# A change to a kernel

A Trainium2 kernel in Tile for eight cores. Each change is traced through the code before it is run; then its result is given, and at the end why.

## The inputs

From the reference program:

~~~python
kernel_name = 'mk_adaln_ffn_d1_seqx_r8_a5725b'
~~~

The reference program's inputs, by name, type and shape, before any split over the cores:

~~~text
x: bfloat16 [32, 128, 128]
cond_1024: bfloat16 [32, 128]
L0_cond_Wx: bfloat16 [128, 512]
L0_cond_Wh: bfloat16 [128, 512]
L0_cond_b: bfloat16 [512]
L0_ffn_norm_weight: bfloat16 [128]
L0_ffn_router_w: bfloat16 [8, 128]
L0_ffn_sw1: bfloat16 [128, 512]
L0_ffn_sb1: bfloat16 [512]
L0_ffn_sw2: bfloat16 [512, 128]
L0_ffn_sb2: bfloat16 [128]
L0_ffn_ew1: bfloat16 [8, 128, 512]
L0_ffn_eb1: bfloat16 [8, 512]
L0_ffn_ew2: bfloat16 [8, 512, 128]
L0_ffn_eb2: bfloat16 [8, 128]
~~~

## The kernel

This version passes the check below.

~~~python
import numpy as np
import concourse.bass as bass
from concourse import mybir
from concourse.masks import make_identity
from concourse.libnrt import PhysicalAddress, get_dma_mask_from_physical, logical_to_physical_core_id
ACT = mybir.ActivationFunctionType
ALU = mybir.AluOpType
F32, BF16, F16, I32 = mybir.dt.float32, mybir.dt.bfloat16, mybir.dt.float16, mybir.dt.int32
B, T = 4, 128
K = 8
HB = 4
TOL = 2.0 ** -9
E, H, D, C = 8, 512, 128, 4
BOTH_ACT = (1, 3, 6)
R2 = 32 + E + 1
WARM, SPIN, KEEP = 13, 44, 44
class Op:
    def __init__(self, prio, cost, emit, deps=(), take=(), give=(), after=0, order=()):
        (self.eng, self.cost), = cost.items()
        self.prio, self.emit, self.deps, self.order = prio, emit, list(deps), list(order)
        self.take, self.give, self.after = take, give, after
LAT = {"DVE": {"DVE": 127, "ACT": 128, "PE": 176, "Pool": 155}, "ACT": {"DVE": 152, "ACT": 140, "PE": 176, "Pool": 155},
       "PE": {"DVE": 196, "ACT": 197, "PE": 0, "Pool": 200}, "Pool": {"DVE": 150, "ACT": 150, "PE": 150, "Pool": 100}}
def arrange(ops, slots):
    free, slots, end, todo, t, out, back = {}, dict(slots), {}, sorted(ops, key=lambda o: o.prio), 0, [], []
    while todo:
        for rel in [r for r in back if r[0] <= t]:
            back.remove(rel)
            slots[rel[1]] += 1
        nxt, pick = [r[0] for r in back], None
        for op in todo:
            if any(d not in end for d in op.deps) or any(d not in end for d in op.order):
                continue
            at = max([op.after, free.get(op.eng, 0)] + [end[d] + LAT[d.eng][op.eng] for d in op.deps])
            if at > t:
                nxt.append(at)
            elif all(slots[p] >= 1 for p in op.take):
                pick = op
                break
        if pick is None:
            t = min(n for n in nxt if n > t)
            continue
        for p in pick.take:
            slots[p] -= 1
        end[pick] = free[pick.eng] = t + pick.cost
        for p in pick.give:
            back.append((end[pick] + 180, p))
        out.append(pick)
        todo.remove(pick)
    return out
def input_shard_spec():
    cores = ("core_a", "core_b", "hbm")
    return {"x": (cores, None, None), "cond_1024": (cores, None)}
def kernel(tc, ins, outs):
    nc = tc.nc
    x, out = ins["x"], outs[0]
    pe, act, dve, pool, sp = nc.tensor, nc.scalar, nc.vector, nc.gpsimd, nc.sync
    with tc.sbuf_pool(name="const", bufs=1) as cp, \
            tc.sbuf_pool(name="work", bufs=2) as wp, \
            tc.sbuf_pool(name="h1p", bufs=HB) as hp, \
            tc.psum_pool(name="pb", bufs=6) as pb, \
            tc.psum_pool(name="pm", bufs=2) as pm:
        act.preload_act_table_set("sigmoid_and_others")
        xr = cp.tile([128, 2, 2, D], BF16, name="xr")
        xf = x[:, :, :].flatten().rearrange("(a p f) -> p a f", a=2, p=128)
        sp.dma_start(out=xr[:].rearrange("p a j d -> p a (j d)"), in_=xf)
        wx = cp.tile([128, 512], BF16, name="wx")
        sp.dma_start(out=wx[:], in_=ins["L0_cond_Wx"][:, :])
        wh = cp.tile([128, 512], BF16, name="wh")
        sp.dma_start(out=wh[:], in_=ins["L0_cond_Wh"][:, :])
        brow = cp.tile([128, 128], BF16, name="brow")
        sel = cp.tile([128, 4, T], BF16, name="sel_t")
        zero = cp.tile([128, 128], BF16, name="zero")
        pool.memset(zero[:], 0.0)
        pool.memset(brow[:], 0.0)
        pool.memset(sel[:], 0.0)
        for r, slot in enumerate((0, 1, 3, 2)):
            pool.memset(sel[32 * r:32 * r + 1, slot, :], 2.0 if slot == 2 else 1.0)
        act.dma_start(out=brow[0:128:32, :], in_=ins["L0_cond_b"][:].rearrange("(g d) -> g d", g=4))
        cond = cp.tile([128, B], BF16, name="cond")
        act.dma_start(out=cond[:], in_=ins["cond_1024"][:, :].rearrange("b d -> d b"))
        ident = cp.tile([128, 128], BF16, name="identity")
        make_identity(nc, ident[:])
        w1 = cp.tile([128, E + 1, H], BF16, name="w1")
        sp.dma_start(out=w1[:, 0:E, :], in_=ins["L0_ffn_ew1"][:, :, :].rearrange("e d h -> d e h"))
        sp.dma_start(out=w1[:, E, :], in_=ins["L0_ffn_sw1"][:, :])
        w2 = cp.tile([128, E + 1, C, D], BF16, name="w2")
        sp.dma_start(out=w2[:, 0:E], in_=ins["L0_ffn_ew2"][:, :, :].rearrange("e (p c) o -> p e c o", c=C))
        sp.dma_start(out=w2[:, E], in_=ins["L0_ffn_sw2"][:, :].rearrange("(p c) o -> p c o", c=C))
        b1b = cp.tile([128, E + 1, C], BF16, name="b1b")
        sp.dma_start(out=b1b[:, 0:E], in_=ins["L0_ffn_eb1"][:, :].rearrange("e (p c) -> p e c", c=C))
        sp.dma_start(out=b1b[:, E], in_=ins["L0_ffn_sb1"][:].rearrange("(p c) -> p c", c=C))
        b2 = cp.tile([R2, D], BF16, name="b2")
        pool.memset(b2[:], 0.0)
        for at in (0, 32):
            sp.dma_start(out=b2[at:at + E, :], in_=ins["L0_ffn_eb2"][:, :])
            sp.dma_start(out=b2[at + E:at + E + 1, :], in_=ins["L0_ffn_sb2"][:].rearrange("(a o) -> a o", a=1))
        rw = cp.tile([E, D], BF16, name="rw")
        sp.dma_start(out=rw[:], in_=ins["L0_ffn_router_w"][:, :])
        nwb = cp.tile([128, 1], BF16, name="nwb")
        sp.dma_start(out=nwb[:], in_=ins["L0_ffn_norm_weight"][:].rearrange("(p a) -> p a", a=1))
        wxg = cp.tile([128, 128], BF16, name="wxg")
        whg = cp.tile([128, 128], BF16, name="whg")
        whn = cp.tile([128, 512], BF16, name="whn")
        wxs = [wx[:, 0:128], wx[:, 128:256], wxg[:], wx[:, 256:384]]
        whs = [wh[:, 0:128], wh[:, 128:256], whg[:], wh[:, 256:384]]
        whm = [whn[:, 0:128], whn[:, 128:256], whn[:, 384:512], whn[:, 256:384]]
        xT = cp.tile([128, B, T], BF16, name="xT")
        hs = [cp.tile([128, B, T + 1], F16, name=f"hs{u}") for u in range(2)]
        pool.memset(hs[0][:], 0.0)
        bank = [pb.tile([128, 4, T], F32, name="bank", tag="z") for b in range(B)]
        spare = pb.tile([128, 128], F32, name="spare", tag="z")
        def spin():
            pe.matmul(spare[:], zero[:], zero[:], start=True, stop=True, skip_group_check=True)
        def bias(b):
            pe.matmul(bank[b][:], brow[:], sel[:], start=True, stop=False, skip_group_check=True)
        with tc.manual_schedule(engines={mybir.EngineType.PE, mybir.EngineType.DVE}):
            for n in range(WARM):
                spin()
            for a in range(2):
                xps = pm.tile([128, 2, 128], BF16, name="xps", tag="m")
                for j in range(2):
                    pe.transpose(xps[:, j, :], xr[:, a, j, :], ident[:])
                dst = xT[:, 2 * a:2 * a + 2, :].rearrange("d b (q j) -> d j (b q)", j=2)
                if a == 0:
                    dve.tensor_copy(dst, xps[:])
                else:
                    act.copy(dst, xps[:])
            bias(0)
            dve.tensor_scalar(wxg[:], wx[:, 384:512], 2.0, None, ALU.mult)
            dve.tensor_copy(hs[0][:, :, 0], cond[:])
            dve.tensor_scalar(whg[:], wh[:, 384:512], 2.0, None, ALU.mult)
            for b in range(B):
                for g in (0, 1, 3, 2):
                    pe.matmul(bank[b][:, g, :], wxs[g], xT[:, b, :], start=False, stop=False, skip_group_check=True)
                for g, w in ((0, whs[0]), (1, whs[1]), (3, whs[3]), (2, wh[:, 384:512]), (2, wh[:, 384:512])):
                    pe.matmul(bank[b][:, g, 0:1], w, hs[0][:, b, 0:1], start=False, stop=True, skip_group_check=True)
                if b < B - 1:
                    bias(b + 1)
            dve.tensor_scalar(whn[:, 0:384], wh[:, 0:384], -1.0, None, ALU.mult)
            dve.tensor_scalar(whn[:, 384:512], wh[:, 384:512], -2.0, None, ALU.mult)
        pool.tensor_copy(hs[1][:, :, 0], hs[0][:, :, 0])
        def sweep_ops(k, b, prio, prev):
            old, new = hs[k % 2], hs[(k + 1) % 2]
            bk, dt, q = bank[b], F16, {}
            def gates():
                q["gt"] = wp.tile([128, 4, T], dt, name=f"gt{b}", tag=f"gt{b}{dt}")
                act.activation(q["gt"][:], bk[:], ACT.Sigmoid)
            def take_old():
                n = 1 if k == 0 else T
                for g in range(4):
                    pe.matmul(bk[:, g, 0:n], whm[g], old[:, b, 0:n], start=False, stop=True, skip_group_check=True)
            def inp():
                q["u"] = wp.tile([128, T], F32, name=f"u{b}")
                dve.scalar_tensor_tensor(q["u"][:], q["gt"][:, 2, :], 0.5, q["gt"][:, 0, :], ALU.subtract, ALU.mult)
            def cell():
                q["cc"] = wp.tile([128, T], F32, name=f"cc{b}")
                dve.tensor_tensor_scan(q["cc"][:], q["gt"][:, 1, :], q["u"][:], 0.0, ALU.mult, ALU.add)
            def tanh():
                q["th"] = wp.tile([128, T], dt, name=f"th{b}", tag=f"th{b}{dt}")
                act.activation(q["th"][:], q["cc"][:], ACT.Tanh, scale=2.0)
            def hid():
                dve.tensor_tensor(new[:, b, 1:T + 1], q["gt"][:, 3, :], q["th"][:], ALU.mult)
            def add_new():
                for g in range(4):
                    pe.matmul(bk[:, g, :], whs[g], new[:, b, 0:T], start=False, stop=True, skip_group_check=True)
            last = k + 1 == K
            o1 = Op(prio, {"ACT": 478}, gates, prev, give=("z",) if last else (), after=0 if k or b == 0 else 420 + 560 * b)
            o2 = Op(prio, {"DVE": 202}, inp, [o1])
            o3 = Op(prio, {"DVE": 316}, cell, [o2])
            o4 = Op(prio, {"ACT": 200}, tanh, [o3])
            o5 = Op(prio, {"DVE": 135}, hid, [o4])
            if last and b == 1:
                idle = [Op(99, {"PE": 66}, spin, [o5], give=("z",) if n + 1 == KEEP else ()) for n in range(KEEP)]
                for p, n in zip(idle, idle[1:]):
                    n.deps.append(p)
                return [o1, o2, o3, o4, o5] + idle, [o5]
            if last:
                return [o1, o2, o3, o4, o5], [o5]
            o6 = Op(prio, {"PE": 110 if k == 0 else 270}, take_old, [o1])
            o7 = Op(prio, {"PE": 270}, add_new, [o5, o6])
            return [o1, o2, o6, o3, o4, o5, o7], [o7]
        hfin, hlast = hs[K % 2], hs[(K - 1) % 2]
        rT = cp.tile([128, E], BF16, name="rT")
        b1 = cp.tile([128, E + 1, C], F32, name="b1")
        pool.tensor_copy(b1[:], b1b[:])
        nb1 = cp.tile([128, E + 1, C], F32, name="nb1")
        pool.tensor_scalar(nb1[:], b1b[:], -1.0, None, ALU.mult)
        b1z = cp.tile([128, E + 1, 2, 64], BF16, name="b1z")
        pool.memset(b1z[:], 0.0)
        for e in range(E + 1):
            if e not in BOTH_ACT:
                pool.tensor_copy(b1z[:, e, :, e:e + 33:32], b1b[:, e, 2:4].unsqueeze(2).broadcast_to([128, 2, 2]))
        b2s = cp.tile([R2, D], F32, name="b2s")
        b2w = cp.tile([128, D], BF16, name="b2w")
        pool.memset(b2w[:], 0.0)
        wides = [cp.tile([128, 2, 128], BF16, name=f"wide{a}") for a in range(2)]
        wide = []
        for a in range(2):
            pool.memset(wides[a][:], 0.0)
            wide.append(wides[a][:, :, 0:64].rearrange("p j (a b) -> p j a b", a=2))
            pool.memset(wide[a][:, :, :, E:E + 1], 1.0)
        def bias_ops(prio, after):
            q = {}
            def f_mm():
                q["c"] = pm.tile([R2, D], F32, name="corr", tag="m")
                todo = [(e, c) for e in range(E + 1) for c in range(2) if e not in BOTH_ACT]
                for e, c in todo:
                    pe.matmul(q["c"][:], b1z[:, e, c, 0:R2], w2[:, e, 2 + c, :], start=(e, c) == todo[0],
                              stop=(e, c) == todo[-1])
            def f_sum():
                dve.tensor_tensor(b2s[:], q["c"][:], b2[:], ALU.add)
            def f_hi():
                dve.tensor_copy(b2w[0:R2], b2s[:])
            def f_lo():
                dve.tensor_tensor(b2w[32:R2], b2s[32:R2], b2w[32:R2], ALU.subtract)
            def f_rps():
                q["r"] = pm.tile([128, E], BF16, name="rps", tag="m")
                pe.transpose(q["r"][:], rw[:], ident[0:E, 0:E])
            def f_rT():
                dve.tensor_copy(rT[:], q["r"][:])
            r = Op(prio, {"PE": 10}, f_rps, take=("m",), after=after)
            r2 = Op(prio, {"DVE": 70}, f_rT, [r], give=("m",))
            a = Op(prio, {"PE": 800}, f_mm, take=("m",), after=after)
            b = Op(prio, {"DVE": 200}, f_sum, [a], give=("m",))
            c = Op(prio, {"DVE": 130}, f_hi, [b])
            return [r, r2, a, b, c, Op(prio, {"DVE": 200}, f_lo, [c])]
        nws = cp.tile([128, 1], F32, name="nws")
        pool.tensor_scalar(nws[:], nwb[:], float(np.sqrt(128.0)), None, ALU.mult)
        ones = cp.tile([128, 128], BF16, name="ones")
        pool.memset(ones[:], 1.0)
        mhalf = cp.tile([128, 2], F32, name="mhalf")
        pool.memset(mhalf[:], -0.5)
        ones16 = cp.tile([128, 1], F16, name="ones16")
        pool.memset(ones16[:], 1.0)
        W = [2 * D + 2, 2 * D]
        flat = [cp.tile([128, W[a]], BF16, name=f"res{a}") for a in range(2)]
        res = [flat[a][:, 0:2 * D].rearrange("p (j d) -> p j d", j=2) for a in range(2)]
        every = [cp.tile([128, 8, W[a]], BF16, name=f"every{a}") for a in range(2)]
        pool.memset(flat[0][:, 2 * D:], 0.0)
        for a in range(2):
            pool.memset(every[a][:], 0.0)
        of = out[:, :, :].flatten().rearrange("(r a p f) -> a p r f", r=8, a=2, p=128)
        def share():
            with tc.collective(replica_groups=[list(range(8))], shared_outs=[every[0][:]], sems=1) as col:
                (recv,) = col.sems
                col.remote_dma_broadcast_einops(every[0][:], flat[0][:], remote_sem=recv, repeat="R p f -> S p R f")
                col.wait_inc(recv, 16, acquire=[every[0][:]])
        def gather():
            with tc.collective(replica_groups=[list(range(8))], shared_outs=[every[1][:]], sems=1) as col:
                (recv,) = col.sems
                for arm in tc.SwitchCoreId([mybir.EngineType.Pool]):
                    rank = arm.logical % 8
                    phys = [logical_to_physical_core_id(arm.logical - rank + r, arm.node_id_4) for r in range(8)]
                    masks = [get_dma_mask_from_physical(p, phys[0]) for p in phys]
                    root = PhysicalAddress.from_phys(phys[0], node_id=arm.node_id_4)
                    col.remote_dma(every[1][:, rank, :], flat[1][:], remote_sem=recv,
                                   pid=root.pnc, routing_id=root.rid, dma_engine_mask=masks[rank])
                    if rank == 0:
                        col.wait_inc(recv, sum(m.bit_count() for m in masks), acquire=[every[1][:]])
        def store(a, engines):
            n = 8 // len(engines)
            for u, eng in enumerate(engines):
                eng.dma_start(out=of[a, :, n * u:n * u + n], in_=every[a][:, n * u:n * u + n, 0:2 * D])
        def two(a):
            return a.rearrange("p (b t) -> p b t", b=2)
        hns, combs, combTs, accs = {}, {}, {}, {}
        order = [0, 1, 2, E, 3, 4, 5, 6, 7]
        def norm_ops(pr, prio, prev, t=""):
            t = t + str(pr)
            hsrc = hfin[:, 2 * pr:2 * pr + 2, 1:T + 1]
            q, ops = {}, []
            def step(eng, cost, emit, take=(), give=(), deps=None):
                ops.append(Op(prio, {eng: cost}, emit, (ops[-1:] or prev) if deps is None else deps, take, give))
                return ops[-1]
            def f_sq():
                q["sq"] = cp.tile([128, 256], BF16, name="sq" + t)
                dve.tensor_tensor(two(q["sq"][:]), hsrc, hsrc, ALU.mult)
            def f_sps():
                q["sps"] = pm.tile([128, 2], F32, name="sps", tag="m")
                for j in range(2):
                    pe.matmul(q["sps"][:, j:j + 1], q["sq"][:, j::2], ones[:, 0:1], start=True, stop=True)
            def f_ssum():
                q["ssum"] = cp.tile([128, 2], F32, name="ssum" + t)
                dve.tensor_scalar(q["ssum"][:], q["sps"][:], 128 * 1e-8, None, ALU.add)
            def f_pow():
                q["rtok"] = cp.tile([128, 2], F16, name="rtok" + t)
                pool.tensor_tensor(q["rtok"][:], q["ssum"][:], mhalf[:], ALU.pow)
            def f_rs():
                q["rs"] = pm.tile([128, 256], F32, name="rs", tag="m")
                for j in range(2):
                    pe.matmul(q["rs"][:, j::2], q["rtok"][:, j:j + 1].broadcast_to([128, 128]), ident[:],
                              start=True, stop=True)
            def f_hn():
                hns[pr] = cp.tile([128, 256], F16, name="hn" + t)
                dve.scalar_tensor_tensor(two(hns[pr][:]), hsrc, nws[:], two(q["rs"][:]), ALU.mult, ALU.mult)
            def f_lps():
                q["lps"] = pm.tile([128, 2, E], F32, name="lps", tag="m")
                for j in range(2):
                    pe.matmul(q["lps"][:, j, :], hns[pr][:, j::2], rT[:], start=True, stop=True)
            def f_prob():
                q["prob"] = cp.tile([128, 2, E], F32, name="prob" + t)
                act.activation(q["prob"][:], q["lps"][:], ACT.Sigmoid)
            def f_max():
                q["m8"] = cp.tile([128, 2, 8], F32, name="m8" + t)
                for j in range(2):
                    dve.max(q["m8"][:, j, :], q["prob"][:, j, :])
            def f_den():
                q["den"] = cp.tile([128, 2], F32, name="den" + t)
                dve.scalar_tensor_tensor(q["den"][:], q["m8"][:, :, 0], 1e-6, q["m8"][:, :, 1], ALU.add, ALU.add)
                dve.memset(q["m8"][:, :, 2:8], -1.0)
            def f_match():
                q["rden"] = cp.tile([128, 2], F32, name="rden" + t)
                dve.reciprocal(q["rden"][:], q["den"][:])
                q["rest"] = cp.tile([128, 2, E], F32, name="rest" + t)
                for j in range(2):
                    dve.match_replace(q["rest"][:, j, :], q["m8"][:, j, :], q["prob"][:, j, :], 0.0)
            def f_sub():
                combs[pr] = cp.tile([128, 2, E], F32, name="comb" + t)
                dve.tensor_tensor(combs[pr][:], q["prob"][:], q["rest"][:], ALU.subtract)
            def f_scale():
                dve.tensor_tensor(combs[pr][:], combs[pr][:], q["rden"][:].unsqueeze(2).broadcast_to([128, 2, E]),
                                  ALU.mult)
            def f_comb9():
                dve.tensor_copy(wide[pr][:, :, :, 0:E], combs[pr][:].unsqueeze(2).broadcast_to([128, 2, 2, E]))
            def f_cT():
                q["cT"] = pm.tile([128, 256], BF16, name="cT", tag="m")
                for j in range(2):
                    pe.transpose(q["cT"][:, 128 * j:128 * j + 128], wides[pr][:, j, :],
                                 ident[:])
            def f_combT():
                combTs[pr] = cp.tile([128, 256], BF16, name="combT" + t)
                dve.tensor_copy(combTs[pr][:], q["cT"][:])
            step("DVE", 202, f_sq)
            step("PE", 60, f_sps, take=("m",))
            step("DVE", 67, f_ssum, give=("m",))
            step("Pool", 664, f_pow)
            step("PE", 132, f_rs, take=("m",))
            hn = step("DVE", 396, f_hn, give=("m",))
            step("PE", 40, f_lps, take=("m",))
            step("ACT", 64, f_prob, give=("m",))
            step("DVE", 154, f_max)
            step("DVE", 130, f_den)
            step("DVE", 220, f_match)
            step("DVE", 80, f_sub)
            comb = step("DVE", 80, f_scale)
            step("DVE", 120, f_comb9)
            step("PE", 140, f_cT, take=("m",))
            cT = step("DVE", 200, f_combT, give=("m",))
            return ops, hn, comb, cT
        def ffn_ops(pr, prio, hn, comb, cT, t=""):
            ops, sums = [], []
            accs[pr] = cp.tile([128, 2, D], F32, name=f"acc{t}{pr}")
            for ei, e in enumerate(order):
                def unit(ei=ei, e=e, q={}):
                    q = {}
                    pri = prio + ei
                    def first(cc):
                        def f():
                            if cc == 0:
                                q["h1"] = hp.tile([128, C, 256], BF16, name="h1")
                            q[cc] = pb.tile([128, 2, 256], F32, name="z", tag="z")
                            for u in range(2):
                                c = 2 * cc + u
                                pe.matmul(q[cc][:, u, :], w1[:, e, c::C], hns[pr][:], start=True, stop=True)
                        return f
                    def relu(c):
                        def f():
                            act.activation(q["h1"][:, c, :], q[c // 2][:, c % 2, :], ACT.Relu, bias=b1[:, e, c:c + 1])
                        return f
                    def relu_left():
                        dve.tensor_tensor(q["h1"][:, 2:4, :], q[1][:],
                                          nb1[:, e, 2:4].unsqueeze(2).broadcast_to([128, 2, 256]), ALU.max)
                    def second(j):
                        def f():
                            if j == 0:
                                q["o"] = pb.tile([128, 2, D], F32, name="o", tag="z")
                            for c in range(C):
                                pe.matmul(q["o"][:, j, :], q["h1"][:, c, j::2], w2[:, e, c, :], start=(c == 0),
                                          stop=(c == C - 1 and e != E))
                            if e == E:
                                pe.matmul(q["o"][:, j, :], combTs[pr][:, 128 * j:128 * j + 128], b2w[:],
                                          start=False, stop=True)
                        return f
                    def add(j):
                        def f():
                            acc, o = accs[pr], q["o"]
                            if e == E:
                                dve.tensor_tensor(acc[:], o[:], acc[:], ALU.add)
                                return
                            dst = res[pr][:, j, :] if e == order[-1] else acc[:, j, :]
                            dve.scalar_tensor_tensor(dst, o[:, j, :], combs[pr][:, j, e:e + 1],
                                                     xr[:, pr, j, :] if ei == 0 else acc[:, j, :], ALU.mult, ALU.add)
                        return f
                    l0 = Op(pri + 0.5, {"PE": 262}, first(0), [hn], take=("h1", "z"))
                    l1 = Op(pri + 0.5, {"PE": 262}, first(1), [hn], order=[l0], take=("z",))
                    r0 = Op(pri, {"ACT": 358}, relu(0), [l0])
                    r1 = Op(pri, {"ACT": 358}, relu(1), [l0], order=[r0], give=("z",))
                    if e in BOTH_ACT:
                        r2 = Op(pri, {"ACT": 358}, relu(2), [l1])
                        r3 = Op(pri, {"ACT": 358}, relu(3), [l1], order=[r2], give=("z",))
                        rs = [r0, r1, r2, r3]
                    else:
                        rs = [r0, r1, Op(pri, {"DVE": 602}, relu_left, [l1], give=("z",))]
                    m0 = Op(pri, {"PE": 265 if e != E else 331}, second(0), rs + ([cT] if e == E else []), take=("z",))
                    m1 = Op(pri, {"PE": 265 if e != E else 331}, second(1), order=[m0], give=("h1",))
                    if e == E:
                        a = [Op(pri, {"DVE": 335}, add(0), [m1] + sums[-1:], give=("z",))]
                    else:
                        a = [Op(pri, {"DVE": 263}, add(0), [m1, comb] + sums[-1:])]
                        a.append(Op(pri, {"DVE": 263}, add(1), [m1, comb] + sums[-1:], order=[a[0]], give=("z",)))
                    sums.append(a[-1])
                    ops.extend([l0, l1] + rs + [m0, m1] + a)
                unit()
            return ops
        diff = cp.tile([128, B * T], F32, name="diff")
        good = cp.tile([128, B * T], BF16, name="good")
        sure = cp.tile([128, 1], F16, name="sure")
        flag = cp.tile([1, 1], I32, name="flag")
        def check_ops(prio, prev, results):
            ops, q = [], {}
            for b in range(B):
                cols = slice(b * T, b * T + T)
                def f_diff(b=b, cols=cols):
                    pool.tensor_tensor(diff[:, cols], hfin[:, b, 1:T + 1], hlast[:, b, 1:T + 1], ALU.subtract)
                def f_mul(cols=cols):
                    pool.tensor_tensor(diff[:, cols], diff[:, cols], diff[:, cols], ALU.mult)
                def f_good(cols=cols):
                    pool.tensor_scalar(good[:, cols], diff[:, cols], TOL * TOL, None, ALU.is_le)
                ops.append(Op(prio, {"Pool": 300}, f_diff, prev[b]))
                ops.append(Op(prio, {"Pool": 330}, f_mul, ops[-1:]))
                ops.append(Op(prio, {"Pool": 400}, f_good, ops[-1:]))
            def f_cols():
                q["c"] = pm.tile([128, 1], F32, name="cnt", tag="m")
                for b in range(B):
                    pe.matmul(q["c"][:], good[:, b * T:b * T + T], ones[:, 0:1], start=(b == 0), stop=(b == B - 1))
            def f_mark():
                dve.tensor_scalar(flat[0][:, 2 * D:2 * D + 1], q["c"][:], B * T - 0.5, None, ALU.is_gt)
            def f_share():
                share()
                store(0, (sp,))
            def f_sure():
                dve.tensor_reduce(sure[:], every[0][:, :, 2 * D], axis=mybir.AxisListType.X, op=ALU.min)
            def f_total():
                q["n"] = pm.tile([1, 1], F32, name="total", tag="m")
                pe.matmul(q["n"][:], sure[:], ones16[:], start=True, stop=True)
            def f_flag():
                dve.tensor_scalar(flag[:], q["n"][:], 127.5, None, ALU.is_lt)
            ops.append(Op(prio, {"PE": 120}, f_cols, ops[2::3], take=("m",)))
            ops.append(Op(prio, {"DVE": 70}, f_mark, ops[-1:], give=("m",)))
            ops.append(Op(prio, {"Pool": 3600}, f_share, ops[-1:] + results))
            ops.append(Op(prio, {"DVE": 70}, f_sure, ops[-1:]))
            ops.append(Op(prio, {"PE": 30}, f_total, ops[-1:], take=("m",)))
            ops.append(Op(prio, {"DVE": 70}, f_flag, ops[-1:], give=("m",)))
            return ops
        steps, ends = [], []
        for b in range(B):
            prev = []
            for k in range(K):
                ops, prev = sweep_ops(k, b, k + 1.1 * (b // 2), prev)
                steps += ops
            ends.append(prev)
        for pr in range(2):
            norm, hn, comb, cT = norm_ops(pr, 0, ends[2 * pr] + ends[2 * pr + 1])
            ffn = ffn_ops(pr, 20 + 20 * pr, hn, comb, cT)
            steps += norm + ffn
            if pr == 0:
                done = ffn[-1:]
        check = check_ops(15, [e + norm[3:4] for e in ends], done)
        steps += check + bias_ops(15, 9000)
        steps += [Op(99, {"PE": 107}, spin, after=150 * n) for n in range(SPIN)]
        Eng = mybir.EngineType
        with tc.manual_schedule(engines={Eng.PE, Eng.Activation, Eng.DVE, Eng.Pool}):
            for op in arrange(steps, {"z": 1, "m": 2, "h1": HB}):
                op.emit()
        _, (bad,) = nc.values_load_multi_w_load_instructions(flag[0:1, 0:1], min_val=0, max_val=1)
        with tc.If(bad > 0):
            hst = cp.tile([128, B], F16, name="hst")
            cst = cp.tile([128, B], F32, name="cst")
            dve.tensor_copy(hst[:], hfin[:, :, 0])
            dve.memset(cst[:], 0.0)
            with tc.For_i(0, T, 1) as t:
                bk = pm.tile([128, 4, B], F32, name="bk", tag="m")
                pe.matmul(bk[:], brow[:], sel[:, :, 0:B], start=True, stop=False, skip_group_check=True)
                for g in range(4):
                    pe.matmul(bk[:, g, :], wxs[g], xT[:, :, bass.ds(t, 1)], start=False, stop=False,
                              skip_group_check=True)
                    pe.matmul(bk[:, g, :], whs[g], hst[:], start=False, stop=True, skip_group_check=True)
                sg = wp.tile([128, 4, B], F32, name="sgf")
                act.activation(sg[:], bk[:], ACT.Sigmoid)
                gg = wp.tile([128, B], F32, name="ggf")
                dve.tensor_scalar(gg[:], sg[:, 2, :], 2.0, -1.0, ALU.mult, ALU.add)
                dve.tensor_tensor(gg[:], gg[:], sg[:, 0, :], ALU.mult)
                dve.tensor_tensor(cst[:], cst[:], sg[:, 1, :], ALU.mult)
                dve.tensor_tensor(cst[:], cst[:], gg[:], ALU.add)
                act.activation(gg[:], cst[:], ACT.Tanh)
                dve.tensor_tensor(hst[:], gg[:], sg[:, 3, :], ALU.mult)
                pool.tensor_copy(hfin[:, :, bass.ds(t + 1, 1)].rearrange("p b a -> p (b a)"), hst[:])
            for pr in range(2):
                ops, hn, comb, cT = norm_ops(pr, 0, [], "f")
                for op in ops + ffn_ops(pr, 0, hn, comb, cT, "f"):
                    op.emit()
            share()
            store(0, (sp,))
        gather()
        store(1, (sp, act))
~~~

## The check

Each version is built for the chip and then run in the instruction-level simulator with its race detector on. The run must end, and the outputs must be finite and agree with the reference within bounds. A version can fail by a data race, a semaphore race, a deadlock, NaN or inf, wrong values, a read of memory that it has not written, or a refusal by the build. The simulator fills memory that was never written with NaN and refuses most reads of bytes that still belong to an earlier tile. Tile gives a tile its slot at its first write; tiles of one tag take their slots in the order in which the code first writes them, while other ready work may be reordered; a deadlock over slots is found when the kernel is built.

## Change 1, to the kernel above

~~~diff
--- before.py
+++ after.py
@@ -19,35 +19,31 @@
         (self.eng, self.cost), = cost.items()
         self.prio, self.emit, self.deps, self.order = prio, emit, list(deps), list(order)
         self.take, self.give, self.after = take, give, after
-LAT = {"DVE": {"DVE": 127, "ACT": 128, "PE": 176, "Pool": 155}, "ACT": {"DVE": 152, "ACT": 140, "PE": 176, "Pool": 155},
-       "PE": {"DVE": 196, "ACT": 197, "PE": 0, "Pool": 200}, "Pool": {"DVE": 150, "ACT": 150, "PE": 150, "Pool": 100}}
-def arrange(ops, slots):
-    free, slots, end, todo, t, out, back = {}, dict(slots), {}, sorted(ops, key=lambda o: o.prio), 0, [], []
-    while todo:
-        for rel in [r for r in back if r[0] <= t]:
-            back.remove(rel)
-            slots[rel[1]] += 1
-        nxt, pick = [r[0] for r in back], None
-        for op in todo:
-            if any(d not in end for d in op.deps) or any(d not in end for d in op.order):
-                continue
-            at = max([op.after, free.get(op.eng, 0)] + [end[d] + LAT[d.eng][op.eng] for d in op.deps])
-            if at > t:
-                nxt.append(at)
-            elif all(slots[p] >= 1 for p in op.take):
-                pick = op
-                break
-        if pick is None:
-            t = min(n for n in nxt if n > t)
-            continue
-        for p in pick.take:
-            slots[p] -= 1
-        end[pick] = free[pick.eng] = t + pick.cost
-        for p in pick.give:
-            back.append((end[pick] + 180, p))
-        out.append(pick)
-        todo.remove(pick)
-    return out
+ORDER = (
+    0, 1, 2, 3, 54, 4, 55, 56, 152, 5, 57, 6, 206, 153, 154, 58, 155, 7, 207, 59, 209, 156, 60, 8, 210, 208, 157, 9,
+    61, 10, 158, 211, 11, 62, 212, 159, 12, 63, 64, 213, 13, 160, 161, 65, 162, 14, 66, 214, 67, 163, 15, 215, 164,
+    68, 17, 165, 216, 18, 16, 69, 166, 494, 515, 19, 514, 71, 505, 217, 20, 167, 72, 70, 218, 21, 169, 501, 219, 73,
+    507, 170, 525, 22, 74, 220, 171, 168, 24, 75, 172, 221, 522, 222, 25, 76, 173, 521, 23, 26, 78, 27, 223, 79, 77,
+    174, 28, 511, 175, 80, 176, 224, 81, 29, 177, 512, 225, 82, 31, 226, 178, 520, 32, 30, 83, 227, 33, 179, 85, 34,
+    228, 86, 499, 506, 35, 484, 230, 519, 84, 87, 231, 487, 36, 88, 180, 232, 229, 38, 89, 523, 516, 181, 503, 233,
+    39, 37, 90, 234, 40, 92, 41, 183, 93, 91, 235, 42, 236, 94, 237, 184, 95, 43, 238, 182, 185, 96, 45, 509, 186,
+    239, 504, 46, 498, 97, 240, 187, 47, 44, 99, 241, 48, 188, 98, 100, 493, 242, 49, 510, 101, 190, 102, 50, 486,
+    244, 189, 103, 502, 51, 478, 191, 104, 52, 192, 245, 105, 193, 53, 106, 243, 246, 194, 247, 107, 492, 260, 108,
+    508, 248, 479, 109, 261, 195, 110, 111, 112, 262, 485, 197, 113, 517, 263, 196, 249, 198, 495, 250, 199, 114,
+    251, 264, 115, 200, 265, 252, 116, 117, 118, 201, 119, 480, 476, 253, 266, 276, 477, 267, 277, 202, 278, 254,
+    268, 280, 285, 279, 120, 286, 255, 269, 295, 203, 296, 289, 270, 121, 122, 256, 290, 123, 124, 281, 271, 299,
+    287, 125, 282, 288, 304, 272, 257, 126, 297, 305, 283, 127, 291, 298, 273, 284, 292, 258, 308, 274, 306, 312,
+    300, 204, 293, 307, 301, 275, 340, 314, 205, 259, 309, 294, 315, 310, 359, 342, 302, 313, 303, 343, 360, 322,
+    361, 316, 311, 323, 362, 128, 317, 331, 326, 332, 324, 318, 467, 325, 335, 319, 461, 333, 363, 464, 341, 320,
+    334, 350, 458, 321, 351, 344, 465, 364, 327, 459, 345, 328, 354, 462, 352, 336, 468, 365, 375, 353, 329, 376,
+    466, 330, 366, 377, 337, 367, 469, 379, 346, 378, 384, 463, 347, 338, 460, 386, 355, 368, 339, 385, 387, 369,
+    356, 348, 388, 470, 370, 380, 349, 389, 394, 371, 357, 381, 396, 471, 395, 358, 403, 382, 397, 472, 390, 383,
+    405, 391, 398, 411, 406, 412, 392, 413, 404, 372, 393, 399, 414, 407, 373, 415, 400, 430, 416, 374, 431, 401,
+    432, 421, 402, 422, 434, 423, 408, 433, 409, 425, 424, 417, 418, 410, 439, 481, 426, 419, 441, 427, 473, 420,
+    440, 442, 449, 428, 443, 450, 429, 435, 444, 453, 436, 451, 474, 445, 452, 437, 129, 446, 438, 130, 131, 132,
+    454, 447, 455, 448, 133, 134, 135, 136, 456, 500, 496, 457, 482, 137, 138, 139, 475, 140, 141, 142, 143, 497,
+    144, 145, 490, 146, 491, 147, 148, 489, 524, 149, 488, 150, 483, 513, 151, 518,
+)
 def input_shard_spec():
     cores = ("core_a", "core_b", "hbm")
     return {"x": (cores, None, None), "cond_1024": (cores, None)}
@@ -471,8 +467,8 @@
         steps += [Op(99, {"PE": 107}, spin, after=150 * n) for n in range(SPIN)]
         Eng = mybir.EngineType
         with tc.manual_schedule(engines={Eng.PE, Eng.Activation, Eng.DVE, Eng.Pool}):
-            for op in arrange(steps, {"z": 1, "m": 2, "h1": HB}):
-                op.emit()
+            for n in ORDER:
+                steps[n].emit()
         _, (bad,) = nc.values_load_multi_w_load_instructions(flag[0:1, 0:1], min_val=0, max_val=1)
         with tc.If(bad > 0):
             hst = cp.tile([128, B], F16, name="hst")
~~~

### Trace

1. The hunks, in order.
   - Hunk 1 deletes `LAT` and `arrange`, which held the simulated clock, the `deps`/`order` test, the `after` times and the slot counts. It adds `ORDER`, a tuple of indices into `steps`.
   - Hunk 2 replaces `for op in arrange(...)` by `for n in ORDER: steps[n].emit()`. `take`, `give`, `deps` and `after` no longer have any effect on these steps. Every buffer of the scheduled region is touched through emission order: PSUM tags `z` (6 buffers) and `m` (2), SBUF tag `h1` (`HB` = 4), and the single-buffer tiles `rT`, `b2w`, `b2s`, `combT` and others.

2. The indices need names. A sweep with k < 7 returns seven ops `[o1, o2, o6, o3, o4, o5, o7]`. The last sweep returns five, plus 44 idle spins for b = 1.
   - b = 0: 7·7 + 5 = 54 ops, 0–53.
   - b = 1: 54–102, 103–107, idle spins 108–151.
   - b = 2: 152–205. b = 3: 206–259.
   - The pair-0 norm has 16 `step` calls: 260–275.
   - An ffn unit has 9 ops, 10 for e in `BOTH_ACT` = (1, 3, 6), and 8 for e = E. In the order 0, 1, 2, 8, 3, 4, 5, 6, 7 this is 9+10+9+8+10+9+9+10+9 = 83. Pair-0 ffn: 276–358.
   - Pair-1 norm: 359–374. Pair-1 ffn: 375–457.
   - `check_ops`: 4·3 + 6 = 18, 458–475.
   - `bias_ops` returns `[r, r2, a, b, c, f_lo]`: 476 is `f_rps`, 477 `f_rT`, 478 `f_mm`, 479 `f_sum`, 480 `f_hi`, 481 `f_lo`.
   - Spins: 44, 482–525.
   The total is 526 and the largest number in `ORDER` is 525, so the numbering agrees with the tuple.

3. Do the sweeps keep their order? For b = 0 the tuple starts 0, 1, 2, 3, 4, 5, 6, 7: `gates`, `inp`, `take_old`, `cell`, `tanh`, `hid`, `add_new`, then the next `gates`. In the middle, "15 ... 17 ... 18, 16" puts `cell` (17) and `tanh` (18) of sweep 2 before `take_old` (16). `take_old` needs only `gates` (14), which is earlier, and `add_new` (20) comes after 19. At the end "49 ... 50 ... 51 ... 52 ... 53" is in order. The Python closures find `q["gt"]`, `q["u"]` and `q["cc"]` set. Nothing breaks in the trips traced.

4. Do the norm steps of pair 0 keep their order? The tuple has 260, 261, 262, 263, 264, 265, 266, 267, 268, 269, 270, 271, 272, 273, 274 and 275, increasing. Step 260 reads `hfin` for b = 0 and 1, written by 53 and 107, and "53 ... 107, 492, 260" has both first. The chain inside the norm closes.

5. Some reads cross from one op list to another, and those had no `deps` entry. `f_lps` (266) runs `pe.matmul(q["lps"][:, j, :], hns[pr][:, j::2], rT[:], ...)`. `rT` comes from `rT = cp.tile([128, E], BF16, name="rT")`, and the only line that writes it is `dve.tensor_copy(rT[:], q["r"][:])` in `f_rT`, op 477. No memset of `rT` is printed. Is 477 emitted before 266?

6. The tuple reads "201, 119, 480, 476, 253, 266, 276, 477, 267, 277". Step 476 transposes `rw` into `rps`, then 266 reads `rT`, and only after 276 does 477 write `rT`. The read therefore stands ahead of the only write in the traced program.
   Can tracking turn this round? Tile derives dependencies from the access history, so at 266 no earlier write of `rT` exists to wait for. At 477 the earlier read is recorded and the write waits on it. The enforced relation is write after read, the wrong direction. `rT` has one buffer and one tile, so no earlier contents exist that the read could mean. The fault holds on every schedule.

7. What did the old code do here? `arrange` also had no edge from 477 to 266. The bias ops became ready at `after=9000` with prio 15, and the clock of the deleted function decided the order. Whatever that order was, the new tuple fixes 266 before 477. The finding of step 6 stands without it.

8. `b2w` is another cross-list read. `f_hi` (480) copies the rounded sum to rows 0–40. `f_lo` (481) turns rows 32–40 into the residual. The E unit of pair 0 is 304–311, with 309 and 310 as `second(0)` and `second(1)`, which read `b2w`. For pair 1 they are 408 and 409. The tuple has 480 early, 309 and 310 in the middle, and "408, 433, 409 ... 410, 439, 481". Both pairs read `b2w` before the residual is formed.
   `wide` holds the weights twice, at columns 0–8 and 32–40, so rows 32–40 would add the rounded sum a second time and double the bias term. The result would be finite but wrong wherever that bias is nonzero. The inputs' biases are not printed, so the size of this second fault cannot be set down. No memory is unwritten there: `pool.memset(b2w[:], 0.0)` and 480 both come first.

9. `combTs`: 275 (`f_combT`) precedes 309 and 374 precedes 408, so those reads close. `corr` from 478 is added by 479 and then rounded by 480, in that order.

10. Do the slots of tag `m` jam? 478 takes one and 479 gives it back before 261. `sps` (261) ends with 262, and `rs` (264) with 265. Then `rps` (476) and `lps` (266) hold the two slots, freed by 477 and 267. No third tile is asked for between them, so no deadlock arises here.

11. Do the slots of tag `z` jam? Six buffers hold four banks, `spare` and one free. `spare` is written by spins up to 518 at the end of the tuple, so five remain once the banks end at 49, 103, 201 and 255. The first ffn tiles come at 276 and 277, after 49, 103 and 201. Around 281 and 304–305 the live tiles are those of 295, 281, 304 and 305, with 286 already freed by 290; 291 makes five and 298 then frees one. The stretch fits. The remaining stretch was not counted slot by slot.

12. Check steps: 470 and 471 precede 472, which shares `flat[0]`. The last pair-0 add is 358, and "372 ... 358 ... 397, 472" keeps it ahead. 473, 474 and 475 follow in order. Nothing is found there.

13. Weighing: the earliest and certain fault is `f_lps` (266) reading `rT` before `f_rT` (477), its only writer. The memory was never written, so the read is caught there, ahead of the doubled bias of step 8, which comes later and depends on the data. If it were only let through as NaN fill, NaN would follow in `lps`, but the unwritten read is met first. The forecast is a read of memory that was never written.

Verdict before the run: it reads memory that it has not written, or goes out of bounds (chance of passing: 3 in 100).

### Result

The version read memory that it had not written, or went out of bounds.

~~~text
concourse.bass_interp.WorkerFailure: Worker process crashed during simulation: 1 (exit code 1), 2 (exit code 1), 3 (exit code 1), 4 (exit code 1), 5 (exit code 1), 6 (exit code 1), 7 (exit code 1), 8 (exit code 1)
Worker 1 raised RuntimeError: Attempt to read data for sbuf tensor rT_235 (id: 26) accessed memory that's uninitialized
(The other workers' errors are in this exception's `raised`, and on stderr.)
~~~

## Trying a fix

Steps 5 and 6 found it: the message's unwritten `rT_235` is the tile `rT`, which step 266 reads and 477 alone fills, later in `ORDER`. The repair must place 477 before 266, and likewise 481 before 309, for the `b2w` reads of step 8.

~~~diff
--- before.py
+++ after.py
@@ -31,5 +31,5 @@
     244, 189, 103, 502, 51, 478, 191, 104, 52, 192, 245, 105, 193, 53, 106, 243, 246, 194, 247, 107, 492, 260, 108,
     508, 248, 479, 109, 261, 195, 110, 111, 112, 262, 485, 197, 113, 517, 263, 196, 249, 198, 495, 250, 199, 114,
-    251, 264, 115, 200, 265, 252, 116, 117, 118, 201, 119, 480, 476, 253, 266, 276, 477, 267, 277, 202, 278, 254,
+    251, 264, 115, 200, 265, 252, 116, 117, 118, 201, 119, 480, 481, 476, 477, 253, 266, 276, 267, 277, 202, 278, 254,
     268, 280, 285, 279, 120, 286, 255, 269, 295, 203, 296, 289, 270, 121, 122, 256, 290, 123, 124, 281, 271, 299,
     287, 125, 282, 288, 304, 272, 257, 126, 297, 305, 283, 127, 291, 298, 273, 284, 292, 258, 308, 274, 306, 312,
@@ -40,5 +40,5 @@
     356, 348, 388, 470, 370, 380, 349, 389, 394, 371, 357, 381, 396, 471, 395, 358, 403, 382, 397, 472, 390, 383,
     405, 391, 398, 411, 406, 412, 392, 413, 404, 372, 393, 399, 414, 407, 373, 415, 400, 430, 416, 374, 431, 401,
-    432, 421, 402, 422, 434, 423, 408, 433, 409, 425, 424, 417, 418, 410, 439, 481, 426, 419, 441, 427, 473, 420,
+    432, 421, 402, 422, 434, 423, 408, 433, 409, 425, 424, 417, 418, 410, 439, 426, 419, 441, 427, 473, 420,
     440, 442, 449, 428, 443, 450, 429, 435, 444, 453, 436, 451, 474, 445, 452, 437, 129, 446, 438, 130, 131, 132,
     454, 447, 455, 448, 133, 134, 135, 136, 456, 500, 496, 457, 482, 137, 138, 139, 475, 140, 141, 142, 143, 497,
~~~

The transpose 476 and copy 477 now both precede 266, so its read of `rT` waits for a write. The residual 481 follows 480 and precedes 309, 310, 408 and 409. All 526 indices remain, each once. Tag `m` holds fewer live tiles than before, since `rps` is released before `lps` is written, and tag `z` is untouched. The remaining risk is another fault later in the fixed order that the early stop hid. Chance of passing: 93 in 100.

The patched version passed the check.

The run confirms that the patched order passes, though it was not run on a chip. Neither hunk was tested without the other, and no run showed the `b2w` fault by itself. The patch cures the `rT` fault by putting the write ahead of its readers, and it keeps the fixed tuple. It gives up the slots of 253, 266 and 276 ahead of 477. Nothing in `ORDER` checks `deps`, so any later edit of the tuple needs the same comparison.

## Why change 1 failed

The rule is that dependencies follow emission order: a read traced before the only write has nothing to wait for. The message names the tile and not its reader. Pair 1's `f_lps`, 365, comes after 477 in the failing tuple, so 266 is the reader.

Before the change only the simulated clock of `arrange`, with `after=9000` and the priorities, ordered the two; no `deps` edge did.

A chip would also be affected (not run): the matmul would take leftover SBUF bytes as router weights.

The trace in hindsight. Step 6 decided it, and its finding holds.

Two steps contain false words. Step 12 says "372 ... 358 ... 397, 472", but 372 stands after 472; the tuple reads "395, 358, 403, 382, 397, 472", so its conclusion about 358 holds. Step 11 says that around 281 the live tiles are "those of 295, 281, 304 and 305"; at 281 they are those of 285, 295, 296 and 281, also four, since 288, which frees 285, and 299, which frees 296, come after 281; the list holds at 305.

Step 8's early read of `b2w` is real in `ORDER`, but the first run stopped before it could show, so its effect is not run. The patched version lacks it, since 481 now stands before 309.

Step 11 left the later slots of tag `z` uncounted. The failing version was built and reached the simulator, and a deadlock over slots is found at the build, so those slots did not jam. The patch leaves the order of the `z` tiles as it was, and the patched version passed.

To carry over. When a dependency-checked scheduler is replaced by a fixed emission list, compare the position of every write of a single-buffer tile with the first read that needs it, including pairs from different op lists that had no declared edge.
